# Finer score/exp hand-off on PE and ScalarE, a split denominator matmul group, and a new max-tile schedule in the attention slot loop

A Trainium2 kernel in raw Bass, reviewed for correctness before it was run.

## The reference

~~~python
import numpy as np
import jax
import jax.numpy as jnp
def _softmax(x, axis=-1):
    return jax.nn.softmax(x, axis=axis)
def _gelu(x):
    return jax.nn.gelu(x, approximate=True)
def _silu(x):
    return jax.nn.silu(x)
def _sigmoid(x):
    return jax.nn.sigmoid(x)
def _layernorm(x, axis=-1, eps=1e-05):
    m = jnp.mean(x, axis=axis, keepdims=True)
    v = jnp.var(x, axis=axis, keepdims=True)
    return (x - m) / jnp.sqrt(v + eps)
def _scatter_add(tgt, idx, src, axis=0):
    return tgt.at[idx].add(src)
def _segment_sum(src, seg, n):
    return jax.ops.segment_sum(src, seg, n)
kernel_name = 'mk_prb_d1_jaxref_r8_756402'
def setup_inputs(seed: int=0):
    np.random.seed(seed)
    _w = jnp.asarray
    def _L0_attn_setup():
        import jax, jax.numpy as jnp
        import numpy as np
        HEADS = 16
        KV_HEADS = 8
        DIMS = 64
        IN_DIMS = 128
        B, S = (2, 256)
        def rope(x):
            seq_len, dim = (x.shape[-2], x.shape[-1])
            thetas = 1.0 / 1250 ** (jnp.arange(0, dim, 2) / dim)
            ang = jnp.arange(1, seq_len + 1)[:, None] * thetas[None, :]
            cos, sin = (jnp.cos(ang), jnp.sin(ang))
            xe, xo = (x[..., ::2], x[..., 1::2])
            real = xe * cos - xo * sin
            imag = xe * sin + xo * cos
            return jnp.stack([real, imag], axis=-1).reshape(x.shape)
        key = jax.random.key(seed)
        k1, k2, k3, k4, k5 = jax.random.split(key, 5)
        q = jax.random.normal(k1, (B, S, IN_DIMS), dtype=jnp.float32)
        sd = 1.0 / np.sqrt(IN_DIMS)
        Wq = jax.random.normal(k2, (IN_DIMS, HEADS * DIMS), dtype=jnp.float32) * sd
        Wk = jax.random.normal(k3, (IN_DIMS, KV_HEADS * DIMS), dtype=jnp.float32) * sd
        Wv = jax.random.normal(k4, (IN_DIMS, KV_HEADS * DIMS), dtype=jnp.float32) * sd
        Wo = jax.random.normal(k5, (HEADS * DIMS, IN_DIMS), dtype=jnp.float32) / np.sqrt(HEADS * DIMS)
        return {'q': q, 'Wq': Wq, 'Wk': Wk, 'Wv': Wv, 'Wo': Wo}
    _L0_attn_in = _L0_attn_setup()
    def _L0_ffn_setup():
        import jax, jax.numpy as jnp
        import numpy as np
        DIM = 128
        HIDDEN = 384
        SCALE = 1.0 / 127.0
        def _dequant(w_int, dtype):
            return w_int.astype(dtype) * jnp.asarray(SCALE, dtype)
        key = jax.random.key(seed)
        k_x, k_g, k_u, k_d = jax.random.split(key, 4)
        x = jax.random.normal(k_x, (4, 256, DIM), dtype=jnp.float32)
        w_gate = jax.random.randint(k_g, (HIDDEN, DIM), -127, 128, dtype=jnp.int32)
        w_up = jax.random.randint(k_u, (HIDDEN, DIM), -127, 128, dtype=jnp.int32)
        w_down = jax.random.randint(k_d, (DIM, HIDDEN), -127, 128, dtype=jnp.int32)
        return {'x': x, 'w_gate': w_gate, 'w_up': w_up, 'w_down': w_down}
    _L0_ffn_in = _L0_ffn_setup()
    _d = {'L0_attn_q': _L0_attn_in['q'], 'L0_attn_Wq': _L0_attn_in['Wq'], 'L0_attn_Wk': _L0_attn_in['Wk'], 'L0_attn_Wv': _L0_attn_in['Wv'], 'L0_attn_Wo': _L0_attn_in['Wo'], 'L0_ffn_w_gate': _L0_ffn_in['w_gate'], 'L0_ffn_w_up': _L0_ffn_in['w_up'], 'L0_ffn_w_down': _L0_ffn_in['w_down']}
    _x0 = _d['L0_attn_q']
    _d['L0_attn_q'] = jax.random.normal(jax.random.fold_in(jax.random.key(seed), 1), (4, 1024, 128), dtype=_x0.dtype)
    del _x0
    return _d
def reference(L0_attn_q, L0_attn_Wq, L0_attn_Wk, L0_attn_Wv, L0_attn_Wo, L0_ffn_w_gate, L0_ffn_w_up, L0_ffn_w_down):
    def _L0_attn_ref(q, Wq, Wk, Wv, Wo):
        import jax, jax.numpy as jnp
        import numpy as np
        HEADS = 16
        KV_HEADS = 8
        DIMS = 64
        IN_DIMS = 128
        B, S = (2, 256)
        def rope(x):
            seq_len, dim = (x.shape[-2], x.shape[-1])
            thetas = 1.0 / 1250 ** (jnp.arange(0, dim, 2) / dim)
            ang = jnp.arange(1, seq_len + 1)[:, None] * thetas[None, :]
            cos, sin = (jnp.cos(ang), jnp.sin(ang))
            xe, xo = (x[..., ::2], x[..., 1::2])
            real = xe * cos - xo * sin
            imag = xe * sin + xo * cos
            return jnp.stack([real, imag], axis=-1).reshape(x.shape)
        batch, seq_len, in_dims = q.shape
        kv = q
        xq = rope(q @ Wq)
        xk = rope(kv @ Wk)
        xv = kv @ Wv
        xk = jnp.repeat(xk, 2, axis=-1)
        xv = jnp.repeat(xv, 2, axis=-1)
        xq = xq.reshape(batch, seq_len, HEADS, DIMS).transpose(0, 2, 1, 3)
        xk = xk.reshape(batch, seq_len, HEADS, DIMS).transpose(0, 2, 3, 1)
        xv = xv.reshape(batch, seq_len, HEADS, DIMS).transpose(0, 2, 1, 3)
        scale = (DIMS / HEADS) ** (-0.5)
        scores = jax.nn.softmax(xq @ xk * scale, axis=-1)
        out = (scores @ xv).transpose(0, 2, 1, 3).reshape(batch, seq_len, -1)
        return out @ Wo
    def _L0_ffn_ref(x, w_gate, w_up, w_down):
        import jax, jax.numpy as jnp
        import numpy as np
        DIM = 128
        HIDDEN = 384
        SCALE = 1.0 / 127.0
        def _dequant(w_int, dtype):
            return w_int.astype(dtype) * jnp.asarray(SCALE, dtype)
        wg = _dequant(w_gate, x.dtype)
        wu = _dequant(w_up, x.dtype)
        wd = _dequant(w_down, x.dtype)
        gate = jnp.einsum('bsd,hd->bsh', x, wg)
        up = jnp.einsum('bsd,hd->bsh', x, wu)
        h = jax.nn.silu(gate) * up
        return jnp.einsum('bsh,dh->bsd', h, wd)
    x = L0_attn_q
    xn = _layernorm(x, axis=-1)
    x = x + _L0_attn_ref(xn, L0_attn_Wq, L0_attn_Wk, L0_attn_Wv, L0_attn_Wo) + _L0_ffn_ref(xn, L0_ffn_w_gate, L0_ffn_w_up, L0_ffn_w_down)
    return x
_drawn_inputs = setup_inputs
def setup_inputs(seed=0):
    import zlib
    import numpy as np
    out = dict(_drawn_inputs(seed))
    spreads = {}
    factors = {'L0_attn_Wq': 8.0, 'L0_attn_Wk': 8.0, 'L0_attn_Wv': 8.0, 'L0_attn_Wo': 8.0}
    for name, (base, spread) in spreads.items():
        noise = np.random.default_rng([zlib.crc32(name.encode()), seed]).standard_normal(out[name].shape)
        drawn = base * np.exp(spread * noise) if base else spread * noise
        out[name] = jnp.asarray(drawn.astype(out[name].dtype))
    for name, factor in factors.items():
        out[name] = (out[name] * factor).astype(out[name].dtype)
    return out
~~~

## The kernel before

This version passed the check below.

~~~python
import numpy as np
import concourse.bass as bass
from concourse import mybir
from contextlib import ExitStack
B, S, D = 4, 1024, 128
HEADS, DIMS = 16, 64
E = DIMS // 2
HG = 4
G = HEADS // HG
STEPS = B * G
UNITS = 2 * STEPS
HALF = S // 2
KT = S // 128
QT = HALF // 128
HID = 384
HT = HID // 128
NT = B * S // 128
SPLIT_K = 3 * E
SCORE_K = SPLIT_K + 2
RING = 4
EPS = 1e-5
TILES = HG * QT
PACKS = 2 * 13
UNITS_B = UNITS // B
SCALE = float(np.float32(1.0 / 127.0))
AT_A = [1, 1, 1, 1, 1, 1]
AT_B = [2, 2, 1, 2, 2, 1]
def build(nc, x, tables, w_qkv, wo_even, wo_odd, w_gu, w_down, ident_in, out):
    F32, F32R, I32 = mybir.dt.float32, mybir.dt.float32r, mybir.dt.int32
    ALU, ACT, AX = mybir.AluOpType, mybir.ActivationFunctionType, mybir.AxisListType
    NW = w_qkv.shape[2]
    NB = NW // 128
    xT_dram = nc.dram_tensor("xT_scratch", (128, 2, B * S), F32, kind="Internal").ap()
    w_dram = nc.dram_tensor("w_scratch", (128, G, 2, NW), F32, kind="Internal").ap()
    y_dram = nc.dram_tensor("y_scratch", (128, NT, D), F32, kind="Internal").ap()
    ctx = ExitStack()
    with ctx:
        def keep(name, shape, dt=F32, scope=ctx):
            return scope.enter_context(nc.sbuf_tensor(name, shape, dt))
        def sem(name):
            return ctx.enter_context(nc.semaphore(name))
        ident = keep("ident", [128, 128])
        ones = keep("ones", [128, E])
        w_stage = keep("w_stage", [128, 2, NB, 128], F32R)
        x_stage = keep("x_stage", [128, 2, S], F32R)
        table = keep("table", [128, 2, 4, HALF])
        rope = keep("rope", [128, 4, HALF])
        qk_stage = keep("qk_stage", [128, 4, 2, HALF], F32R)
        v_stage = keep("v_stage", [128, KT, 128])
        v_sb = [keep(f"v{n}", [128, KT, 128]) for n in range(2)]
        wo_sum = keep("wo_sum", [128, G, D])
        wo_stage = [keep(f"wo_stage{n}", [128, D]) for n in range(2)]
        row_max = keep("row_max", [128, TILES])
        max_hl = keep("max_hl", [128, 2, TILES])
        max_rows = keep("max_rows", [2 * TILES, 128])
        o_raw = keep("o_raw", [128, HALF])
        den = keep("den", [128, HALF])
        den_inv = keep("den_inv", [128, QT, HG])
        y_part = keep("y_part", [128, HALF])
        o_norm = keep("o_norm", [128, HALF])
        y_acc = keep("y_acc", [128, KT, D])
        wgu = keep("wgu", [128, 2, 2 * HT, 128], F32R)
        wdn = keep("wdn", [128, HT, D])
        qk_pack = [None, None]
        with ExitStack() as early:
            wgu_int = keep("wgu_int", [128, 2 * HT, 128], I32, early)
            wdn_int = keep("wdn_int", [128, HT, D], I32, early)
            wo_e = keep("wo_e", [128, G, D], F32, early)
            wo_o = keep("wo_o", [128, G, D], F32, early)
            w_split = keep("w_split", [128, G, 2, NW], F32R, early)
            wgu_f = keep("wgu_f", [128, 2 * HT, 128], F32, early)
        qk_pack[0] = keep("qk_pack0", [128, 2, 2, HG, HALF], F32R)
        with ExitStack() as early:
            xn = keep("xn", [128, NT, D], F32, early)
            w_raw = keep("w_raw", [128, G, NW], F32, early)
            stats = keep("stats", [128, NT, 6], F32, early)
            mean_var = keep("mean_var", [128, NT, 2], F32, early)
            rstd = keep("rstd", [128, 4, NT], F32, early)
        with ExitStack() as early:
            x_ffn = keep("x_ffn", [128, 2, S], F32R, early)
            hidden = keep("hidden", [128, HT, HALF], F32, early)
            silu = keep("silu", [128, HALF], F32, early)
            y_ffn = keep("y_ffn", [128, KT, D], F32, early)
        qk_pack[1] = keep("qk_pack1", [128, 2, 2, HG, HALF], F32R)
        with ExitStack() as early:
            xT_hl = keep("xT_hl", [128, 2, B * S], F32, early)
        prob = keep("prob", [128, RING, HG, HALF])
        with ExitStack() as early:
            x_all = keep("x_all", [128, NT, D], F32, early)
        prob_sum = keep("prob_sum", [128, 2, HG, HALF])
        bank_o = ctx.enter_context(nc.psum_tensor("bank_o", [128, 512], F32))
        bank_m = ctx.enter_context(nc.psum_tensor("bank_m", [128, 512], F32))
        bank_s = ctx.enter_context(nc.psum_tensor("bank_s", [128, 2, 512], F32))
        scores = ctx.enter_context(nc.psum_tensor("scores", [128, 4, 512], F32))
        where = [bank_o, bank_s[:, 0, :], bank_s[:, 1, :], bank_m] + [scores[:, c, :] for c in range(4)]
        x_in, const_in, w_saved, xT_saved = sem("x_in"), sem("const_in"), sem("w_saved"), sem("xT_saved")
        wx_in, table_in, xf_in, y_saved, y_in = sem("wx_in"), sem("table_in"), sem("xf_in"), sem("y_saved"), sem("y_in")
        packed, max_packed, wo_in, out_done = sem("packed"), sem("max_packed"), sem("wo_in"), sem("out_done")
        stats_done, aggr_done, var_done, sqrt_done = sem("stats_done"), sem("aggr_done"), sem("var_done"), sem("sqrt_done")
        newton, xn_done, xT_ready, xT_hi, xT_lo = sem("newton"), sem("xn_done"), sem("xT_ready"), sem("xT_hi"), sem("xT_lo")
        w_hi, w_lo, filled, gu_f, gu_hi, gu_lo, wo_done = (sem("w_hi"), sem("w_lo"), sem("filled"), sem("gu_f"),
                                                          sem("gu_hi"), sem("gu_lo"), sem("wo_done"))
        gate_ready, up_ready, silu_done, hid_done = sem("gate_ready"), sem("up_ready"), sem("silu_done"), sem("hid_done")
        down_ready, yf_done = sem("down_ready"), sem("yf_done")
        proj_ready, rope_read, rope_done, hi_done, lo_done, v_staged = (sem("proj_ready"), sem("rope_read"),
            sem("rope_done"), sem("hi_done"), sem("lo_done"), sem("v_staged"))
        max_ready, max_read, max_hi, max_lo, maxT_ready, maxT_read = (sem("max_ready"), sem("max_read"),
            sem("max_hi"), sem("max_lo"), sem("maxT_ready"), sem("maxT_read"))
        score_ready, prob_ready, pv_done, pair_done, sum_done, den_ready = (sem("score_ready"),
            sem("prob_ready"), sem("pv_done"), sem("pair_done"), sem("sum_done"), sem("den_ready"))
        o_read, den_read, denT_ready, inv_done, inv_spread, inv_ready = (sem("o_read"), sem("den_read"),
            sem("denT_ready"), sem("inv_done"), sem("inv_spread"), sem("inv_ready"))
        o_done, y_ready, y_read, y_added = sem("o_done"), sem("y_ready"), sem("y_read"), sem("y_added")
        block = ctx.enter_context(nc.Block())
        def at_least(eng, s, n):
            if isinstance(n, int) and n <= 0:
                return
            eng.wait_ge(s, n)
        def is_first(u):
            return isinstance(u, int) and u == 0
        def pairs_of_steps(eng, body):
            body(0, False)
            with eng.Fori(1, STEPS // 2 - 1) as i:
                body(i, False)
            body(STEPS // 2 - 1, True)
        def is_second(u):
            return isinstance(u, int) and u <= 1
        def capped(n, most):
            return min(n, most) if isinstance(n, int) else n
        @block.sync
        def _(sp):
            for b in range(B):
                sp.dma_start(x_all[:, b * KT:(b + 1) * KT, :], x[b].rearrange("(n p) d -> p n d", p=128)).then_inc(x_in, 16)
            sp.dma_start(ident[:], ident_in).then_inc(const_in, 16)
            sp.dma_start(w_raw[:], w_qkv.rearrange("g p n -> p g n")).then_inc(const_in, 16)
            sp.dma_start(wgu_int[:], w_gu).then_inc(const_in, 16)
            sp.dma_start(wdn_int[:], w_down).then_inc(const_in, 16)
            sp.dma_start(wo_e[:], wo_even).then_inc(const_in, 16)
            sp.dma_start(wo_o[:], wo_odd).then_inc(const_in, 16)
            sp.dma_start(table[:], tables[0]).then_inc(table_in, 16)
            sp.wait_ge(w_hi, G)
            sp.wait_ge(w_lo, G)
            sp.dma_start(w_dram, w_split[:].bitcast(F32)).then_inc(w_saved, 16)
            sp.wait_ge(xT_hi, B * S // 512)
            sp.wait_ge(xT_lo, B * S // 512)
            sp.dma_start(xT_dram, xT_hl[:]).then_inc(xT_saved, 16)
            sp.wait_ge(w_saved, 16)
            sp.wait_ge(xT_saved, 16)
            def load_wx(g, b):
                sp.dma_start(w_stage[:].bitcast(F32).rearrange("p a c m -> p a (c m)"),
                             w_dram[:, bass.ds(g, 1), :, :].rearrange("p g a n -> p (g a) n")).then_inc(wx_in, 16)
                sp.dma_start(x_stage[:].bitcast(F32), xT_dram[:, :, bass.ds(b * S, S)]).then_inc(wx_in, 16)
            def load_tables(g):
                sp.dma_start(table[:].rearrange("p t c q -> p (t c q)"),
                             tables[bass.ds(g, 1)].rearrange("g p t c q -> p (g t c q)")).then_inc(table_in, 16)
            def pack_half(n, t):
                for h in range(HG):
                    for r, parts in enumerate((slice(0, 3, 2), slice(0, 4, 3), slice(1, 3))):
                        sp.dma_start(qk_pack[n][r * E:(r + 1) * E, :, t, h, :].bitcast(F32),
                                     qk_stage[h * E:(h + 1) * E, parts, t, :].bitcast(F32)).then_inc(packed, 16)
                sp.dma_start(v_sb[n][:, t * QT:(t + 1) * QT, :], v_stage[:, t * QT:(t + 1) * QT, :]).then_inc(packed, 16)
            def pack_max(v, n, t):
                sp.wait_ge(maxT_read, v + 1)
                sp.dma_start(qk_pack[n][SPLIT_K:SCORE_K, 0, t].bitcast(F32).rearrange("r h q -> r (h q)"),
                             max_rows[:]).then_inc(max_packed, 16)
            load_wx(0, 0)
            sp.wait_ge(lo_done, 4)
            sp.wait_ge(v_staged, 2)
            load_wx(1, 0)
            load_tables(1)
            sp.wait_ge(gu_lo, 1)
            sp.wait_ge(wo_done, 1)
            pack_half(0, 0)
            pack_half(0, 1)
            for b in range(B):
                at_least(sp, down_ready, 2 * b)
                if b == 0:
                    sp.wait_ge(xT_lo, B * S // 512)
                    sp.wait_ge(xT_ready, B * S // 512)
                sp.dma_start(x_ffn[:].bitcast(F32), xT_dram[:, :, b * S:(b + 1) * S]).then_inc(xf_in, 16)
                if b > 0:
                    sp.wait_ge(yf_done, 2 * b)
                    sp.dma_start(y_dram[:, (b - 1) * KT:b * KT, :], y_ffn[:]).then_inc(y_saved, 16)
            sp.wait_ge(yf_done, 2 * B)
            sp.dma_start(y_dram[:, (B - 1) * KT:B * KT, :], y_ffn[:]).then_inc(y_saved, 16)
            sp.wait_ge(y_saved, 16 * B)
            sp.dma_start(y_acc[:], y_dram[:, 0:KT, :]).then_inc(y_in, 16)
            pack_max(0, 0, 0)
            def store_out(b):
                sp.dma_start(out[bass.ds(b, 1)].rearrange("b (n p) d -> p (b n) d", p=128), y_acc[:]).then_inc(out_done, 16)
            def step(s, b, g, last_pair):
                n = g % 2
                if not (last_pair and n == 1):
                    at_least(sp, pv_done, 16 * s)
                if not last_pair:
                    nxt = g + 2
                    sp.wait_ge(proj_ready, 10 * s + 20)
                    sp.wait_ge(rope_done, 4 * s + 8)
                    load_wx(nxt % G, b + nxt // G)
                    load_tables(nxt % G)
                if not (last_pair and n == 1):
                    sp.wait_ge(lo_done, 4 * s + 6)
                    sp.wait_ge(v_staged, 2 * s + 3)
                    pack_half(1 - n, 0)
                sp.dma_start(wo_stage[n][:], wo_sum[:, g, :]).then_inc(wo_in, 16)
                if not (last_pair and n == 1):
                    sp.wait_ge(v_staged, 2 * s + 4)
                    sp.wait_ge(lo_done, 4 * s + 8)
                    pack_half(1 - n, 1)
                pack_max(2 * s + 1, n, 1)
                if g == 0 and not (isinstance(b, int) and b == 0):
                    sp.wait_ge(y_added, 2 * s)
                    store_out(b - 1)
                    sp.wait_ge(out_done, 16 * b)
                    sp.dma_start(y_acc[:], y_dram[:, bass.ds(b * KT, KT), :]).then_inc(y_in, 16)
                if not (last_pair and n == 1):
                    pack_max(2 * s + 2, 1 - n, 0)
            def batch(b, last):
                for g in range(G):
                    step(4 * b + g, b, g, last and g >= G - 2)
            batch(0, False)
            with sp.Fori(1, B - 1) as b:
                batch(b, False)
            batch(B - 1, True)
            sp.wait_ge(y_added, UNITS)
            store_out(B - 1)
            sp.wait_ge(out_done, 16 * B)
        @block.tensor
        def _(pe):
            mm = nc.tensor.matmul
            def project(c, w, t, s):
                cols = slice(t * HALF, (t + 1) * HALF)
                pe.wait_ge(wx_in, 32 * (s + 1))
                at_least(pe, rope_read, 4 * w + c - 3)
                for n, (a, r) in enumerate(((0, 0), (1, 0), (0, 1))):
                    last = mm(scores[:, c, :], w_stage[:, a, c, :], x_stage[:, r, cols], start=n == 0, stop=n == 2)
                last.then_inc(proj_ready, 1)
            def project_v(w, t):
                for j in range(QT):
                    at = t * HALF + j * 128
                    for n, (a, r) in enumerate(((0, 0), (1, 0), (0, 1))):
                        last = mm(bank_m[:, j * 128:(j + 1) * 128], x_stage[:, r, at:at + 128], w_stage[:, a, 4, :],
                                  start=n == 0, stop=n == 2)
                last.then_inc(proj_ready, 1)
            def max_tile(v, m, n, t):
                at_least(pe, max_read, TILES * v + m - 1)
                h = m // QT
                for c in range(2):
                    last = mm(scores[:, 2 * (m % 2) + c, :], qk_pack[n][0:SPLIT_K, 0, t, h, (m % QT) * 128:(m % QT + 1) * 128],
                              qk_pack[n][0:SPLIT_K, 1, c, h, :], start=True, stop=True)
                last.then_inc(max_ready, 1)
            def transpose_max(v):
                pe.wait_ge(max_lo, v + 1)
                nc.tensor.transpose(bank_m[0:2 * TILES, 0:128], max_hl[:].rearrange("p a m -> p (a m)"), ident[:]).then_inc(maxT_ready, 1)
            def pv(u, kt, n):
                pe.wait_ge(prob_ready, 16 * u + 2 * kt + 2)
                if kt == 0:
                    at_least(pe, o_read, u)
                for h in range(HG):
                    last = mm(bank_o[h * E:(h + 1) * E, :], v_sb[n][:, kt, h * E:(h + 1) * E], prob[:, kt % RING, h, :],
                              start=kt == 0, stop=kt == KT - 1)
                last.then_inc(pv_done, 1)
            def denominators(u, t):
                pe.wait_ge(sum_done, 5 * u + 5)
                at_least(pe, y_read, u)
                pe.wait_ge(v_staged, capped(u + 5, UNITS))
                for z, part in enumerate((prob_sum[:, t], prob[:, (KT - 1) % RING])):
                    for h in range(HG):
                        last = mm(bank_m[h * E:(h + 1) * E, :], ones[:], part[:, h, :], start=z == 0, stop=z == 1)
                last.then_inc(den_ready, 1)
            def transpose_den(u):
                pe.wait_ge(den_read, u + 1)
                for j in range(QT):
                    last = nc.tensor.transpose(bank_m[:, j * 128:(j + 1) * 128], den[:, j * 128:(j + 1) * 128], ident[:])
                last.then_inc(denT_ready, 1)
            def transpose_inv(u):
                pe.wait_ge(inv_spread, u + 1)
                for j in range(QT):
                    last = nc.tensor.transpose(bank_m[:, j * 128:(j + 1) * 128], den[:, j * 128:(j + 1) * 128], ident[:])
                last.then_inc(inv_ready, 1)
            def project_out(u, n, s):
                pe.wait_ge(o_done, u + 1)
                pe.wait_ge(wo_in, 16 * (s + 1))
                pe.wait_ge(v_staged, capped(u + 6, UNITS))
                for j in range(QT):
                    last = mm(bank_m[:, j * D:(j + 1) * D], o_norm[:, j * 128:(j + 1) * 128], wo_stage[n][:], start=True, stop=True)
                last.then_inc(y_ready, 1)
            pe.wait_ge(const_in, 16 * 6)
            for n in range(NT // 4):
                pe.wait_ge(xn_done, 4 * n + 4)
                for k in range(4):
                    last = nc.tensor.transpose(where[n][:, k * 128:(k + 1) * 128], xn[:, 4 * n + k, :], ident[:])
                last.then_inc(xT_ready, 1)
            pe.wait_ge(xT_hi, NT // 4)
            pe.wait_ge(xT_lo, NT // 4)
            for w in range(4):
                for c in range(4):
                    project(c, w, w % 2, w // 2)
                at_least(pe, v_staged, w)
                project_v(w, w % 2)
            pe.wait_ge(rope_read, 16)
            pe.wait_ge(v_staged, 4)
            pe.wait_ge(gu_lo, 1)
            pe.wait_ge(gu_hi, 1)
            pe.wait_ge(gu_f, 2)
            pe.wait_ge(packed, 16 * PACKS)
            gate_bank = [bank_o, bank_s[:, 0, :]]
            for c in range(2 * B):
                if c % 2 == 0:
                    pe.wait_ge(xf_in, 16 * (c // 2 + 1))
                    for m in range(4):
                        max_tile(0, 2 * c + m, 0, 0)
                cols = slice((c % 2) * HALF, (c % 2 + 1) * HALF)
                for m in range(HT):
                    n = c * HT + m
                    for k, (dst, q) in enumerate(((gate_bank[n % 2], m), (bank_m, HT + m))):
                        if k == 0:
                            at_least(pe, silu_done, n - 1)
                        else:
                            at_least(pe, hid_done, n)
                        for z, (a, r) in enumerate(((0, 0), (1, 0), (0, 1))):
                            last = mm(dst[:, :], wgu[:, a, q, :], x_ffn[:, r, cols], start=z == 0, stop=z == 2)
                        last.then_inc(gate_ready if k == 0 else up_ready, 1)
                pe.wait_ge(hid_done, HT * (c + 1))
                at_least(pe, yf_done, c)
                for j in range(QT):
                    for m in range(HT):
                        last = mm(bank_s[:, 1, j * D:(j + 1) * D], hidden[:, m, j * 128:(j + 1) * 128], wdn[:, m, :],
                                  start=m == 0, stop=m == HT - 1)
                last.then_inc(down_ready, 1)
            transpose_max(0)
            pe.wait_ge(yf_done, 2 * B)
            pe.wait_ge(silu_done, 2 * B * HT)
            pe.wait_ge(filled, 3)
            def slot(i, j, t, last_pair):
                u, s = 4 * i + 2 * j + t, 2 * i + j
                v, w = u + 1, u + 4
                v_n, v_t = (j, 1) if t == 0 else (1 - j, 0)
                do_max = not (last_pair and j == 1 and t == 1)
                tiles = iter(range(TILES))
                def maxima(count):
                    if do_max:
                        for _ in range(count):
                            max_tile(v, next(tiles), v_n, v_t)
                for kt in range(KT):
                    if kt == 0:
                        pe.wait_ge(max_packed, 16 * u + 16)
                        if do_max:
                            if t == 1:
                                pe.wait_ge(packed, 16 * PACKS * (s + 2))
                    for p in range(HG // 2):
                        at_least(pe, prob_ready, 16 * u + 2 * kt + p)
                        for h in (2 * p, 2 * p + 1):
                            last = mm(bank_s[:, h % 2, :],
                                      qk_pack[j][0:SCORE_K, 1, kt // QT, h, (kt % QT) * 128:(kt % QT + 1) * 128],
                                      qk_pack[j][0:SCORE_K, 0, t, h, :], start=True, stop=True)
                        last.then_inc(score_ready, 1)
                        if p == 0:
                            if kt == 0 and do_max:
                                pe.wait_ge(rope_read, capped(4 * u + 14, 4 * UNITS))
                            if kt < 6:
                                maxima(AT_A[kt])
                            elif not last_pair:
                                if kt == 6:
                                    pe.wait_ge(max_read, TILES * (v + 1))
                                project(2 * (kt - 6), w, t, s + 2)
                            if kt > 0:
                                pv(u, kt - 1, j)
                            elif not is_first(u):
                                pv(u - 1, KT - 1, j if t == 1 else 1 - j)
                    if kt == 0 and do_max:
                        pe.wait_ge(rope_read, capped(4 * u + 16, 4 * UNITS))
                    if kt < 6:
                        maxima(1)
                    if kt == 1 and not is_second(u):
                        project_out(u - 2, 1 - j, s - 1)
                    if kt == 2 and not is_first(u):
                        denominators(u - 1, 1 - t)
                    if kt == 4 and not is_first(u):
                        transpose_den(u - 1)
                    if kt == 5 and not is_first(u):
                        transpose_inv(u - 1)
                    if kt < 6:
                        maxima(AT_B[kt] - 1)
                    if kt == 6 and do_max:
                        at_least(pe, o_done, u)
                        transpose_max(v)
                    if not last_pair:
                        if kt == 6:
                            project(1, w, t, s + 2)
                        if kt == 7:
                            project(3, w, t, s + 2)
                            pe.wait_ge(maxT_read, v + 1)
                            project_v(w, t)
            def body(i, last_pair):
                for j in range(2):
                    for t in range(2):
                        slot(i, j, t, last_pair)
            pairs_of_steps(pe, body)
            pv(UNITS - 1, KT - 1, 1)
            project_out(UNITS - 2, 1, STEPS - 1)
            denominators(UNITS - 1, 1)
            transpose_den(UNITS - 1)
            transpose_inv(UNITS - 1)
            project_out(UNITS - 1, 1, STEPS - 1)
        @block.scalar
        def _(act):
            A = nc.scalar.activation
            def round_hi(c, w, t, s):
                act.wait_ge(rope_done, 2 * w + c + 1)
                at_least(act, packed, 16 * PACKS * s)
                nc.scalar.copy(qk_stage[:, 2 * c, t, :], rope[:, 2 * c, :]).then_inc(hi_done, 1)
            def stage_v(w, t, s):
                act.wait_ge(proj_ready, 5 * w + 5)
                at_least(act, packed, 16 * PACKS * s)
                nc.scalar.copy(v_stage[:, t * QT:(t + 1) * QT, :].rearrange("p n d -> p (n d)"), bank_m[:]).then_inc(v_staged, 1)
            def read_maxT(v):
                act.wait_ge(maxT_ready, v + 1)
                at_least(act, max_packed, 16 * v)
                nc.scalar.copy(max_rows[:], bank_m[0:2 * TILES, 0:128]).then_inc(maxT_read, 1)
            act.wait_ge(var_done, 1)
            A(rstd[:, 1, :], rstd[:, 0, :], ACT.Sqrt).then_inc(sqrt_done, 1)
            act.wait_ge(const_in, 16 * 6)
            for g in range(G):
                nc.scalar.copy(w_split[:, g, 0, :], w_raw[:, g, :]).then_inc(w_hi, 1)
            act.wait_ge(gu_f, 1)
            nc.scalar.copy(wgu[:, 0], wgu_f[:]).then_inc(gu_hi, 1)
            for n in range(NT // 4):
                act.wait_ge(xT_ready, n + 1)
                nc.scalar.copy(xT_hl[:, 0, n * 512:(n + 1) * 512].bitcast(F32R), where[n][:, :]).then_inc(xT_hi, 1)
            for w in range(4):
                stage_v(w, w % 2, w // 2)
                if w < 3:
                    for c in range(2):
                        round_hi(c, w, w % 2, w // 2)
            gate_bank = [bank_o, bank_s[:, 0, :]]
            for n in range(2 * B * HT):
                act.wait_ge(gate_ready, n + 1)
                at_least(act, hid_done, n)
                A(silu[:], gate_bank[n % 2][:, :], ACT.Silu).then_inc(silu_done, 1)
            read_maxT(0)
            def read_o(u):
                act.wait_ge(pv_done, 8 * u + 8)
                at_least(act, o_done, u)
                nc.scalar.copy(o_raw[:], bank_o[:]).then_inc(o_read, 1)
            def read_den(u):
                act.wait_ge(den_ready, u + 1)
                at_least(act, inv_ready, u)
                nc.scalar.copy(den[:], bank_m[:]).then_inc(den_read, 1)
            def read_y(u):
                act.wait_ge(y_ready, u + 1)
                at_least(act, y_added, u)
                nc.scalar.copy(y_part[:], bank_m[:]).then_inc(y_read, 1)
            def slot(i, j, t, last_pair):
                u, s = 4 * i + 2 * j + t, 2 * i + j
                first = is_first(u)
                staged = not (last_pair and (j, t) != (0, 0))
                for kt in range(KT):
                    if not (first and kt < RING):
                        act.wait_ge(pv_done, 8 * u + kt - 3)
                        for before, s_used, n_used in ((0, sum_done, 5 * u - 1), (1, pair_done, u), (2, sum_done, 5 * u),
                                                       (3, den_ready, u), (4, sum_done, 5 * u + 1), (5, sum_done, 5 * u + 1),
                                                       (6, sum_done, 5 * u + 2), (7, sum_done, 5 * u + 3)):
                            if before == kt:
                                act.wait_ge(s_used, n_used)
                    for p in range(HG // 2):
                        act.wait_ge(score_ready, 16 * u + 2 * kt + p + 1)
                        A(prob[:, kt % RING, 2 * p:2 * p + 2, :], bank_s[:], ACT.Exp).then_inc(prob_ready, 1)
                        at = (kt, p)
                        if at == (0, 0) and not first:
                            read_o(u - 1)
                        if at == (0, 1) and not first and staged:
                            stage_v(u + 3, 1 - t, s + 1 + t)
                        if at == (1, 0) and staged:
                            round_hi(0, u + 3, 1 - t, s + 1 + t)
                        if at == (1, 1) and staged:
                            round_hi(1, u + 3, 1 - t, s + 1 + t)
                        if at == (2, 0) and not is_second(u):
                            read_y(u - 2)
                        if at == (2, 1) and not first:
                            read_den(u - 1)
                    if kt == 6 and not (last_pair and j == 1 and t == 1):
                        read_maxT(u + 1)
            def body(i, last_pair):
                for j in range(2):
                    for t in range(2):
                        slot(i, j, t, last_pair)
            pairs_of_steps(act, body)
            read_o(UNITS - 1)
            read_y(UNITS - 2)
            read_den(UNITS - 1)
            read_y(UNITS - 1)
        @block.vector
        def _(dve):
            V = nc.vector
            def rotate(w, t, s):
                at_least(dve, lo_done, 2 * w)
                dve.wait_ge(table_in, 16 * (s + 1))
                for c in range(4):
                    dve.wait_ge(proj_ready, 5 * w + c + 1)
                    V.tensor_tensor(rope[:, c, :], scores[:, c, :], table[:, t, c, :], ALU.mult).then_inc(rope_read, 1)
                for k in range(2):
                    dve.wait_ge(rope_read, 4 * w + 2 * k + 2)
                    V.tensor_tensor(rope[:, 2 * k, :], rope[:, 2 * k, :], rope[:, 2 * k + 1, :], ALU.add).then_inc(rope_done, 1)
            def reduce_tile(v, m):
                dve.wait_ge(max_ready, TILES * v + m + 1)
                V.tensor_reduce(row_max[:, m:m + 1], scores[:, 2 * (m % 2):2 * (m % 2) + 2, :].rearrange("p c k -> p (c k)"),
                                axis=AX.X, op=ALU.max).then_inc(max_read, 1)
            def split_max(v):
                dve.wait_ge(max_read, TILES * v + TILES)
                at_least(dve, maxT_ready, v)
                V.tensor_copy(max_hl[:, 0, :].bitcast(F32R), row_max[:]).then_inc(max_hi, 1)
                dve.wait_ge(max_hi, v + 1)
                V.tensor_tensor(max_hl[:, 1, :], row_max[:], max_hl[:, 0, :], ALU.subtract).then_inc(max_lo, 1)
            V.memset(ones[:], 1.0).then_inc(filled, 1)
            dve.wait_ge(x_in, 16 * B)
            for n in range(NT):
                V.bn_stats(stats[:, n, :], x_all[:, n, :]).then_inc(stats_done, 1)
            for n in range(NT):
                dve.wait_ge(stats_done, n + 1)
                V.bn_aggr(mean_var[:, n, :], stats[:, n, :]).then_inc(aggr_done, 1)
            dve.wait_ge(aggr_done, NT)
            V.tensor_scalar(rstd[:, 0, :], mean_var[:, :, 1], EPS, None, ALU.add).then_inc(var_done, 1)
            dve.wait_ge(sqrt_done, 1)
            V.reciprocal(rstd[:, 2, :], rstd[:, 1, :]).then_inc(newton, 1)
            dve.wait_ge(newton, 1)
            V.tensor_tensor(rstd[:, 3, :], rstd[:, 2, :], rstd[:, 2, :], ALU.mult).then_inc(newton, 1)
            dve.wait_ge(newton, 2)
            V.tensor_tensor(rstd[:, 1, :], rstd[:, 3, :], rstd[:, 0, :], ALU.mult).then_inc(newton, 1)
            dve.wait_ge(newton, 3)
            V.tensor_scalar(rstd[:, 3, :], rstd[:, 1, :], -0.5, 1.5, ALU.mult, ALU.add).then_inc(newton, 1)
            dve.wait_ge(newton, 4)
            V.tensor_tensor(rstd[:, 1, :], rstd[:, 2, :], rstd[:, 3, :], ALU.mult).then_inc(newton, 1)
            dve.wait_ge(newton, 5)
            for n in range(NT):
                V.tensor_scalar(xn[:, n, :], x_all[:, n, :], mean_var[:, n, 0:1], rstd[:, 1, n:n + 1],
                                ALU.subtract, ALU.mult).then_inc(xn_done, 1)
            dve.wait_ge(const_in, 16 * 6)
            for g in range(G):
                dve.wait_ge(w_hi, g + 1)
                V.tensor_tensor(w_split[:, g, 1, :], w_raw[:, g, :], w_split[:, g, 0, :].bitcast(F32), ALU.subtract).then_inc(w_lo, 1)
            V.tensor_scalar(wgu_f[:], wgu_int[:], SCALE, None, ALU.mult).then_inc(gu_f, 1)
            V.tensor_scalar(wdn[:], wdn_int[:], SCALE, None, ALU.mult).then_inc(gu_f, 1)
            V.tensor_tensor(wo_sum[:], wo_e[:], wo_o[:], ALU.add).then_inc(wo_done, 1)
            dve.wait_ge(gu_hi, 1)
            V.tensor_tensor(wgu[:, 1], wgu_f[:], wgu[:, 0].bitcast(F32), ALU.subtract).then_inc(gu_lo, 1)
            for n in range(NT // 4):
                dve.wait_ge(xT_hi, n + 1)
                V.tensor_tensor(xT_hl[:, 1, n * 512:(n + 1) * 512], where[n][:, :], xT_hl[:, 0, n * 512:(n + 1) * 512],
                                ALU.subtract).then_inc(xT_lo, 1)
            for w in range(4):
                rotate(w, w % 2, w // 2)
            for c in range(2 * B):
                if c % 2 == 0:
                    for m in range(4):
                        reduce_tile(0, 2 * c + m)
                at_least(dve, down_ready, c)
                for m in range(HT):
                    n = c * HT + m
                    dve.wait_ge(silu_done, n + 1)
                    dve.wait_ge(up_ready, n + 1)
                    V.tensor_tensor(hidden[:, m, :], silu[:], bank_m[:], ALU.mult).then_inc(hid_done, 1)
                dve.wait_ge(down_ready, c + 1)
                at_least(dve, y_saved, 16 * (c // 2))
                V.tensor_tensor(y_ffn[:, (c % 2) * QT:(c % 2 + 1) * QT, :].rearrange("p n d -> p (n d)"), bank_s[:, 1, :],
                                x_all[:, c * QT:(c + 1) * QT, :].rearrange("p n d -> p (n d)"), ALU.add).then_inc(yf_done, 1)
            split_max(0)
            def pair_sum(u):
                dve.wait_ge(prob_ready, 16 * u + 12)
                dve.wait_ge(pv_done, 8 * u + 5)
                V.tensor_tensor(prob[:, 4 % RING], prob[:, 4 % RING], prob[:, 5 % RING], ALU.add).then_inc(pair_done, 1)
            def invert(u):
                dve.wait_ge(denT_ready, u + 1)
                V.reciprocal(den_inv[:], bank_m[:].rearrange("p (j h e) -> p j h e", j=QT, h=HG)[:, :, :, 0]).then_inc(inv_done, 1)
                dve.wait_ge(inv_done, u + 1)
                V.tensor_copy(den[:].rearrange("p (j h e) -> p j h e", j=QT, h=HG),
                              den_inv[:].unsqueeze(3).to_broadcast([128, QT, HG, E])).then_inc(inv_spread, 1)
            def normalise(u):
                dve.wait_ge(inv_ready, u + 1)
                dve.wait_ge(o_read, u + 1)
                at_least(dve, y_ready, u)
                V.tensor_tensor(o_norm[:], o_raw[:], bank_m[:], ALU.mult).then_inc(o_done, 1)
            def slot(i, j, t, last_pair):
                u = 4 * i + 2 * j + t
                do_max = not (last_pair and j == 1 and t == 1)
                if do_max:
                    for m in range(TILES):
                        reduce_tile(u + 1, m)
                        if m == 13 and not is_first(u):
                            invert(u - 1)
                    split_max(u + 1)
                else:
                    invert(u - 1)
                if not is_first(u):
                    normalise(u - 1)
                pair_sum(u)
                if not last_pair:
                    rotate(u + 4, t, 2 * i + j + 2)
            def body(i, last_pair):
                for j in range(2):
                    for t in range(2):
                        slot(i, j, t, last_pair)
            pairs_of_steps(dve, body)
            invert(UNITS - 1)
            normalise(UNITS - 1)
        @block.gpsimd
        def _(pool):
            TT = nc.gpsimd.tensor_tensor
            def split_lo(w, t):
                for k in range(2):
                    pool.wait_ge(hi_done, 2 * w + k + 1)
                    TT(qk_stage[:, 2 * k + 1, t, :], rope[:, 2 * k, :], qk_stage[:, 2 * k, t, :].bitcast(F32), ALU.subtract).then_inc(lo_done, 1)
            for w in range(3):
                split_lo(w, w % 2)
            pool.wait_ge(w_saved, 16)
            pool.wait_ge(gu_lo, 1)
            pool.wait_ge(lo_done, 6)
            nc.gpsimd.memset(qk_pack[0][SPLIT_K:SCORE_K, 1].bitcast(F32), -1.0).then_inc(filled, 1)
            pool.wait_ge(y_saved, 16 * B)
            nc.gpsimd.memset(qk_pack[1][SPLIT_K:SCORE_K, 1].bitcast(F32), -1.0).then_inc(filled, 1)
            pool.wait_ge(filled, 3)
            def add_probs(u, t):
                at_least(pool, den_ready, u - 1)
                pool.wait_ge(prob_ready, 16 * u + 4)
                TT(prob_sum[:, t], prob[:, 0], prob[:, 1], ALU.add).then_inc(sum_done, 1)
                for n, kt in enumerate((2, 3, 4, 6)):
                    if kt == 4:
                        pool.wait_ge(pair_done, u + 1)
                    else:
                        pool.wait_ge(prob_ready, 16 * u + 2 * kt + 2)
                    pool.wait_ge(sum_done, 5 * u + n + 1)
                    TT(prob_sum[:, t], prob_sum[:, t], prob[:, kt % RING], ALU.add).then_inc(sum_done, 1)
            def add_out(u, t, b):
                pool.wait_ge(y_read, u + 1)
                pool.wait_ge(y_in, 16 * b + 16)
                at_least(pool, y_added, u)
                y = y_acc[:, t * QT:(t + 1) * QT, :].rearrange("p n d -> p (n d)")
                TT(y, y_part[:], y, ALU.add).then_inc(y_added, 1)
            def slot(i, j, t, last_pair):
                u = 4 * i + 2 * j + t
                if not (last_pair and (j, t) != (0, 0)):
                    split_lo(u + 3, 1 - t)
                if not is_second(u):
                    add_out(u - 2, t, (u - 2) // UNITS_B)
                add_probs(u, t)
            def body(i, last_pair):
                for j in range(2):
                    for t in range(2):
                        slot(i, j, t, last_pair)
            pairs_of_steps(pool, body)
            add_out(UNITS - 2, 0, B - 1)
            add_out(UNITS - 1, 1, B - 1)
_INPUTS = ["x", "tables", "w_qkv", "wo_even", "wo_odd", "w_gu", "w_down", "ident_in"]
def _tables():
    f = np.float32
    def angles(dim):
        e = np.arange(0, dim, 2).astype(f) / f(dim)
        theta = f(1.0) / (np.float64(1250.0) ** e.astype(np.float64)).astype(f)
        a = (np.arange(1, S + 1).astype(f)[None, :] * theta[:, None]).astype(np.float64)
        return np.cos(a).astype(f), np.sin(a).astype(f)
    qc, qs = angles(HEADS * DIMS)
    kc, ks = angles(HEADS * E)
    p = _order().reshape(G, 128)
    half = f(0.5)
    sign = np.where(p % 2 == 0, f(-1), f(1))[:, :, None]
    t = np.stack([(qc + qs)[p] * half, (qc - qs)[p] * half, kc[p // 2], ks[p // 2] * sign], axis=2)
    t = t.reshape(G, 128, 4, 2, HALF).transpose(0, 1, 3, 2, 4)
    return np.ascontiguousarray(t.astype(f))
def _order():
    return (np.arange(HEADS)[:, None] * E + np.concatenate([np.arange(0, E, 2), np.arange(1, E, 2)])[None, :]).reshape(-1)
def kernel(**inputs):
    import concourse.bacc as bacc
    from concourse.bass_utils import run_bass_kernel_spmd
    x = np.ascontiguousarray(inputs["L0_attn_q"])
    wq, wk, wv, wo = (np.asarray(inputs[f"L0_attn_{n}"]) for n in ("Wq", "Wk", "Wv", "Wo"))
    p = _order()
    swapped = p.reshape(HEADS, 2, E // 2)[:, ::-1].reshape(-1)
    cols = [wq[:, 2 * p], wq[:, 2 * p + 1], wk[:, p], wk[:, swapped], wv]
    w_qkv = np.stack([c.reshape(D, G, 128) for c in cols], axis=2).transpose(1, 0, 2, 3).reshape(G, D, 5 * 128)
    pairs = wo.reshape(G, 128, 2, D)
    gu = np.concatenate([np.asarray(inputs["L0_ffn_w_gate"]), np.asarray(inputs["L0_ffn_w_up"])], axis=0)
    arrays = {
        "x": x,
        "tables": _tables(),
        "w_qkv": np.ascontiguousarray(w_qkv),
        "wo_even": np.ascontiguousarray(pairs[:, :, 0].transpose(1, 0, 2)),
        "wo_odd": np.ascontiguousarray(pairs[:, :, 1].transpose(1, 0, 2)),
        "w_gu": np.ascontiguousarray(gu.T.reshape(D, 2 * HT, 128)),
        "w_down": np.ascontiguousarray(np.asarray(inputs["L0_ffn_w_down"]).T.reshape(HT, 128, D).transpose(1, 0, 2)),
        "ident_in": np.eye(128, dtype=np.float32),
    }
    nc = bacc.Bacc("TRN2", target_bir_lowering=False, num_devices=1)
    args = [nc.dram_tensor(n, arrays[n].shape, mybir.dt.from_np(arrays[n].dtype), kind="ExternalInput").ap() for n in _INPUTS]
    out = nc.dram_tensor("out", (B, S, D), mybir.dt.float32, kind="ExternalOutput").ap()
    build(nc, *args, out)
    r = run_bass_kernel_spmd(nc, [arrays], core_ids=[0])
    return r.results[0]["out"]
~~~

## The change

The score banks are handed back to TensorE one at a time. Each score matmul signals `score_ready` by itself, the second head pair is exponentiated head by head, and each matmul waits only for the exp that frees its own bank. The denominator accumulation is cut in two, so the half that needs only the last `prob` slot runs before the half that waits for GpSimd's running sum, with a max tile between them. `AT_B` is rebalanced so the remaining max tiles fill the gaps, and all counts on `prob_ready` and `score_ready` move to 24 and 32 per unit.

~~~diff
--- before.py
+++ after.py
@@ -23,9 +23,9 @@
 PACKS = 2 * 13
 UNITS_B = UNITS // B
 SCALE = float(np.float32(1.0 / 127.0))
 AT_A = [1, 1, 1, 1, 1, 1]
-AT_B = [2, 2, 1, 2, 2, 1]
+AT_B = [2, 2, 2, 2, 1, 1]
 def build(nc, x, tables, w_qkv, wo_even, wo_odd, w_gu, w_down, ident_in, out):
     F32, F32R, I32 = mybir.dt.float32, mybir.dt.float32r, mybir.dt.int32
     ALU, ACT, AX = mybir.AluOpType, mybir.ActivationFunctionType, mybir.AxisListType
     NW = w_qkv.shape[2]
@@ -252,23 +252,26 @@
             def transpose_max(v):
                 pe.wait_ge(max_lo, v + 1)
                 nc.tensor.transpose(bank_m[0:2 * TILES, 0:128], max_hl[:].rearrange("p a m -> p (a m)"), ident[:]).then_inc(maxT_ready, 1)
             def pv(u, kt, n):
-                pe.wait_ge(prob_ready, 16 * u + 2 * kt + 2)
+                pe.wait_ge(prob_ready, 24 * u + 3 * kt + 3)
                 if kt == 0:
                     at_least(pe, o_read, u)
                 for h in range(HG):
                     last = mm(bank_o[h * E:(h + 1) * E, :], v_sb[n][:, kt, h * E:(h + 1) * E], prob[:, kt % RING, h, :],
                               start=kt == 0, stop=kt == KT - 1)
                 last.then_inc(pv_done, 1)
-            def denominators(u, t):
-                pe.wait_ge(sum_done, 5 * u + 5)
-                at_least(pe, y_read, u)
-                pe.wait_ge(v_staged, capped(u + 5, UNITS))
-                for z, part in enumerate((prob_sum[:, t], prob[:, (KT - 1) % RING])):
-                    for h in range(HG):
-                        last = mm(bank_m[h * E:(h + 1) * E, :], ones[:], part[:, h, :], start=z == 0, stop=z == 1)
-                last.then_inc(den_ready, 1)
+            def denominators(u, t, z):
+                if z == 0:
+                    at_least(pe, y_read, u)
+                    pe.wait_ge(v_staged, capped(u + 5, UNITS))
+                else:
+                    pe.wait_ge(sum_done, 5 * u + 5)
+                part = prob_sum[:, t] if z == 1 else prob[:, (KT - 1) % RING]
+                for h in range(HG):
+                    last = mm(bank_m[h * E:(h + 1) * E, :], ones[:], part[:, h, :], start=z == 0, stop=z == 1)
+                if z == 1:
+                    last.then_inc(den_ready, 1)
             def transpose_den(u):
                 pe.wait_ge(den_read, u + 1)
                 for j in range(QT):
                     last = nc.tensor.transpose(bank_m[:, j * 128:(j + 1) * 128], den[:, j * 128:(j + 1) * 128], ident[:])
@@ -348,14 +351,13 @@
                         if do_max:
                             if t == 1:
                                 pe.wait_ge(packed, 16 * PACKS * (s + 2))
                     for p in range(HG // 2):
-                        at_least(pe, prob_ready, 16 * u + 2 * kt + p)
                         for h in (2 * p, 2 * p + 1):
-                            last = mm(bank_s[:, h % 2, :],
-                                      qk_pack[j][0:SCORE_K, 1, kt // QT, h, (kt % QT) * 128:(kt % QT + 1) * 128],
-                                      qk_pack[j][0:SCORE_K, 0, t, h, :], start=True, stop=True)
-                        last.then_inc(score_ready, 1)
+                            at_least(pe, prob_ready, 24 * u + 3 * kt + (-1, 0, 1, 1)[h])
+                            mm(bank_s[:, h % 2, :],
+                               qk_pack[j][0:SCORE_K, 1, kt // QT, h, (kt % QT) * 128:(kt % QT + 1) * 128],
+                               qk_pack[j][0:SCORE_K, 0, t, h, :], start=True, stop=True).then_inc(score_ready, 1)
                         if p == 0:
                             if kt == 0 and do_max:
                                 pe.wait_ge(rope_read, capped(4 * u + 14, 4 * UNITS))
                             if kt < 6:
@@ -370,19 +372,21 @@
                                 pv(u - 1, KT - 1, j if t == 1 else 1 - j)
                     if kt == 0 and do_max:
                         pe.wait_ge(rope_read, capped(4 * u + 16, 4 * UNITS))
                     if kt < 6:
-                        maxima(1)
+                        maxima(min(1, AT_B[kt]))
                     if kt == 1 and not is_second(u):
                         project_out(u - 2, 1 - j, s - 1)
                     if kt == 2 and not is_first(u):
-                        denominators(u - 1, 1 - t)
+                        denominators(u - 1, 1 - t, 0)
                     if kt == 4 and not is_first(u):
                         transpose_den(u - 1)
                     if kt == 5 and not is_first(u):
                         transpose_inv(u - 1)
                     if kt < 6:
-                        maxima(AT_B[kt] - 1)
+                        maxima(max(0, AT_B[kt] - 1))
+                    if kt == 2 and not is_first(u):
+                        denominators(u - 1, 1 - t, 1)
                     if kt == 6 and do_max:
                         at_least(pe, o_done, u)
                         transpose_max(v)
                     if not last_pair:
@@ -398,9 +402,10 @@
                         slot(i, j, t, last_pair)
             pairs_of_steps(pe, body)
             pv(UNITS - 1, KT - 1, 1)
             project_out(UNITS - 2, 1, STEPS - 1)
-            denominators(UNITS - 1, 1)
+            denominators(UNITS - 1, 1, 0)
+            denominators(UNITS - 1, 1, 1)
             transpose_den(UNITS - 1)
             transpose_inv(UNITS - 1)
             project_out(UNITS - 1, 1, STEPS - 1)
         @block.scalar
@@ -463,10 +468,15 @@
                                                        (6, sum_done, 5 * u + 2), (7, sum_done, 5 * u + 3)):
                             if before == kt:
                                 act.wait_ge(s_used, n_used)
                     for p in range(HG // 2):
-                        act.wait_ge(score_ready, 16 * u + 2 * kt + p + 1)
-                        A(prob[:, kt % RING, 2 * p:2 * p + 2, :], bank_s[:], ACT.Exp).then_inc(prob_ready, 1)
+                        if p == 0:
+                            act.wait_ge(score_ready, 32 * u + 4 * kt + 2)
+                            A(prob[:, kt % RING, 0:2, :], bank_s[:], ACT.Exp).then_inc(prob_ready, 1)
+                        else:
+                            for h in (2, 3):
+                                act.wait_ge(score_ready, 32 * u + 4 * kt + h + 1)
+                                A(prob[:, kt % RING, h, :], bank_s[:, h % 2, :], ACT.Exp).then_inc(prob_ready, 1)
                         at = (kt, p)
                         if at == (0, 0) and not first:
                             read_o(u - 1)
                         if at == (0, 1) and not first and staged:
@@ -565,9 +575,9 @@
                 V.tensor_tensor(y_ffn[:, (c % 2) * QT:(c % 2 + 1) * QT, :].rearrange("p n d -> p (n d)"), bank_s[:, 1, :],
                                 x_all[:, c * QT:(c + 1) * QT, :].rearrange("p n d -> p (n d)"), ALU.add).then_inc(yf_done, 1)
             split_max(0)
             def pair_sum(u):
-                dve.wait_ge(prob_ready, 16 * u + 12)
+                dve.wait_ge(prob_ready, 24 * u + 18)
                 dve.wait_ge(pv_done, 8 * u + 5)
                 V.tensor_tensor(prob[:, 4 % RING], prob[:, 4 % RING], prob[:, 5 % RING], ALU.add).then_inc(pair_done, 1)
             def invert(u):
                 dve.wait_ge(denT_ready, u + 1)
@@ -620,15 +630,15 @@
             nc.gpsimd.memset(qk_pack[1][SPLIT_K:SCORE_K, 1].bitcast(F32), -1.0).then_inc(filled, 1)
             pool.wait_ge(filled, 3)
             def add_probs(u, t):
                 at_least(pool, den_ready, u - 1)
-                pool.wait_ge(prob_ready, 16 * u + 4)
+                pool.wait_ge(prob_ready, 24 * u + 6)
                 TT(prob_sum[:, t], prob[:, 0], prob[:, 1], ALU.add).then_inc(sum_done, 1)
                 for n, kt in enumerate((2, 3, 4, 6)):
                     if kt == 4:
                         pool.wait_ge(pair_done, u + 1)
                     else:
-                        pool.wait_ge(prob_ready, 16 * u + 2 * kt + 2)
+                        pool.wait_ge(prob_ready, 24 * u + 3 * kt + 3)
                     pool.wait_ge(sum_done, 5 * u + n + 1)
                     TT(prob_sum[:, t], prob_sum[:, t], prob[:, kt % RING], ALU.add).then_inc(sum_done, 1)
             def add_out(u, t, b):
                 pool.wait_ge(y_read, u + 1)
~~~

## The check

The check is the build for the chip, then a run in the instruction-level simulator with its race detector on. The run must end, and the outputs must be finite and agree with the reference within bounds. The ways it can end:

A. it passes
B. a data race: two accesses to the same memory (SBUF, PSUM or DRAM) that nothing orders, a PSUM bank conflict among them
C. a semaphore race: a wait that different increments can meet, or an increment or clear that is not ordered with a wait and can change what the wait sees
D. deadlock or hang: instructions wait on each other for ever, whether the build finds the cycle, the simulator stops, or the run times out
E. NaN or inf turns up in an output or on the way
F. wrong values: finite, but they differ from the reference by more than the check allows
G. a read of memory that was never written or still holds another tile's data, or an access out of bounds
H. the build refuses the kernel: no space, an operand or instruction that the hardware rules do not allow, or a check of the builder such as low-precision accumulation
I. the chip stops the program with an error

## The review, before the run

**`bank_s` hand-off (highest risk).** ScalarE now increments `prob_ready` three times per kt: heads 0–1 give 3kt+1, head 2 gives 3kt+2, head 3 gives 3kt+3. PE waits for `24 * u + 3 * kt + (-1, 0, 1, 1)[h]`.
- h=0 rewrites bank 0, last read by head 2 of the previous kt, which is count 3kt-1.
- h=1 rewrites bank 1, last read by head 3, which is 3kt.
- h=2 and h=3 need only the joint exp, 3kt+1.
- Across units, 24(u+1)-1 is head 2 of kt=7.
- At u=0, kt=0 the values -1 and 0 are skipped by `at_least`; the earlier waits on `yf_done` and `silu_done` cover both banks.

PE may now write one bank while ScalarE reads the other. The PSUM skill page states collisions per bank and quadrant, so this is legal.

**`score_ready`.** There are four increments per kt and 32 per unit. The joint exp waits for 4kt+2, the single ones for `4 * kt + h + 1`, that is +3 and +4. ScalarE is the only waiter and PE the only incrementer.

**Other `prob_ready` waiters.** All are converted:
- `pv` waits for 24u+3kt+3, a whole slot.
- `pair_sum` waits for 24u+18, which is kt 0–5.
- `add_probs` waits for 24u+6, then 3kt+3.

No 16u form is left on this semaphore.

**Split denominators.** z=0 reads `prob[:, 3]` from kt=7 of unit u-1 and no longer waits for `sum_done`. `pv(u - 1, KT - 1, ...)` at kt=0 of the same slot already waited for 24u, so the data is complete. After the loop, `pv(UNITS - 1, KT - 1, 1)` does the same.

That slot is overwritten by the exp at kt=3, which waits for `(3, den_ready, u)`. `den_ready` is raised only by z=1, after z=0 in PE order. z=1 keeps the `sum_done` wait for `prob_sum`.

**`bank_m` between z=0 and z=1.**
- Only a max tile runs on PE there, and it writes `scores`.
- `read_y` and `stage_v` are closed by the `y_read` and `v_staged` waits, now ahead of z=0.
- The normalise read is closed by `o_done`, waited for in `project_out`, or in the previous slot's kt=6 when u=1.
- `read_den` waits for `den_ready`.
- `start` on z=0 clears each quadrant once and z=1 accumulates; nothing else writes the bank.

**Max tiles and DVE order (least trusted place).** AT_A sums to 6 and the new AT_B to 10, giving 16 = TILES. Cumulative counts after each kt are 3, 6, 9, 12, 14, 16.

DVE runs `invert(u - 1)` after reducing tile 13. PE issues tile 13 at kt=4, then `transpose_den`. Tile 14 needs 13 reads and tile 15 needs 14 reads (tiles 0–13), all before `invert`. `transpose_inv` follows tile 15 and waits for `inv_spread`, which needs neither tile 14 nor tile 15. There is no cycle.

Tile 8, now ahead of z=1, needs seven reductions. DVE can make those without the denominator. Tile 0 and tile 1 still sit behind their `rope_read` waits, since AT_A[0]=1 and `min(1, AT_B[0])`=1. kt=6 starts projections only after all 16 reads.

**ScalarE cycles.** `read_o` waits for the pv issued between the two head pairs at kt=0. `read_y` waits for kt=1's `project_out`. `read_den` comes after both single exps of kt=2, so PE's z=1 does not wait on a later ScalarE step. GpSimd's sum for u-1 depends on `pair_done`, which needs only slot u-1 work.

**Ring reuse.** All `pv_done`, `pair_done` and `sum_done` waits sit before the first of the three writes to a slot. `prob_sum` reuse by `den_ready` is unchanged.

**Shapes and numerics.** The single exps are [128, 512] to [128, 512] fp32. Only the order of two addends in the denominator changes. The largest counts, 768 and 1024, are below the 6656 that `packed` already reaches. The symbolic `+ -1` is the one new expression form; negative offsets such as `kt - 3` were already in use.

Chances: A 93%, B 2%, C 1%, D 2%, E 0.3%, F 0.7%, G 0.3%, H 0.6%, I 0.1%.
Forecast: A

## The result

The version passed the check.

## Which parts matter

Each of these was run through the same check:

- the change without its part at lines 467 to 569 (from `act.wait_ge(score_ready, 16 * u + 2 * kt + p + 1)`) of the kernel before: failed with a data race ("PsumBankConflict: PSUM bank conflict (core 0): Activation READ(bank_s) and the earlier PE WRITE(bank_s) both use PSUM bank 3, partitions 0-31, and nothing orders them: the earlier instruction is PE instruction #403 and engine Activation is only synchronized with PE instructions through #402. Two engines may not access one 2048-byte PSUM bank within the same 32-partition quadrant at the same time, reads included and whether or not their bytes overlap (here partitions 0-127 on PE and 0-127 on Activation): the bank is one single-ported RAM per partition and")
- the change without its part at lines 624 to 630 (from `pool.wait_ge(prob_ready, 16 * u + 4)`) of the kernel before: failed with a data race ("RaceCondition: Single-core race (core 0) / READ(prob) without proper synchronization with prior op WRITE(prob) which is Activation instruction #59, but this READ is only synchronized with Activation instructions through #57. / Prior Instruction I-4307 : ACT Activation wait:S[score_ready]>=11 out=[dt.float32@prob_set+5120:[[8192, 128], [1, 512]]] in=[dt.float32@bank_s_set:[[1024, 128], [1, 512]], 0, 1, 0] func=ActivationFunctionType.Exp  update:S[prob_ready]++1")

## Why

**Counts on `score_ready`.** Each score matmul now carries `.then_inc(score_ready, 1)`, which gives four increments per kt and 32 per unit. The joint exp reads both banks of `bank_s`, so it must wait for the second matmul: `act.wait_ge(score_ready, 32 * u + 4 * kt + 2)`. The run without the ScalarE and `pair_sum` part decides this. There the old `16 * u + 2 * kt + p + 1` asks for 1 at u=0, kt=0, p=0, which head 0 alone satisfies. The tool reported Activation reading `bank_s` against "PE instruction #403", with Activation synchronised only "through #402". One missing matmul fits a wait that is one count too small, and a wait of `4 * kt + 1` would fail in the same way.

**Counts on `prob_ready`.** ScalarE gives three increments per kt. The run with the old GpSimd waits shows why every consumer had to move. The reported writer waited for `score_ready` >= 11, which is 32·0 + 4·2 + 2 + 1, so u=0, kt=2, h=2. Its output offset 5120 is 2·2048 + 2·512, which is ring slot 2, head 2.

The old wait for adding that slot was 16·0 + 2·2 + 2 = 6. Six increments now mean only that kt=0 and kt=1 are finished. The new `24 * u + 3 * kt + 3` asks for 9.

The first add is also too weak under the old count: 4 reaches only the joint exp of kt=1. The code explains why it was not the one reported. `split_lo(3, 1)` comes first on GpSimd and waits for `hi_done` 8. The preamble gives six of those, and the eighth is the `round_hi` after head 3 of kt=1. On ScalarE the joint exp of kt=2 follows it, then head 2 of kt=2. If that head-2 exp is #59, this `round_hi` is #57, the number in the message. An unrelated wait covered the first add.

**Return of the banks to PE.** `24 * u + 3 * kt + (-1, 0, 1, 1)[h]` names the exp that last read the bank. That is head 2 of the previous kt for bank 0, head 3 for bank 1, and this kt's joint exp for heads 2 and 3. An offset of -2 for h=0, or 0 for h=2, would let PE write a bank that an exp still reads. Not run.

**Denominator halves.** z=0 reads `prob[:, 3]` without waiting for `sum_done`. The `pv(u - 1, KT - 1, ...)` at kt=0 of the same slot already waited for 24(u-1) + 3·7 + 3 = 24u. Slot 3 is rewritten only after `(3, den_ready, u)`, and `den_ready` comes only from z=1. An increment on z=0 would have let `read_den` take half a sum. Not run.

The max tile between the halves writes `scores`, so the open group in `bank_m` is untouched. The four heads write 32 partitions each. The Trainium skill's page "PSUM — Partial Sum Buffer" says a matmul with `first_mm` clears the flags per bank and quadrant; taking `start` as that mark, each head's flags are cleared once.

**Max tiles.** The cumulative counts after kt 0 to 5 are 3, 6, 9, 12, 14 and 16, so the iterator is used up exactly. At kt=4, tiles 12 and 13 are issued and then `transpose_den`, which is what `invert` needs after DVE reduces tile 13. Tiles 14 and 15 need 13 and 14 reads, all before `invert` in DVE order.

**Not settled.** The two runs test the consumer counts on ScalarE and on GpSimd. The `pair_sum` count on DVE was left out together with the ScalarE part, and the failure reported there is ScalarE's. That count, the PE offsets, the split denominator, the `AT_B` order and the count in `pv` rest on reading plus the pass of the whole.

## On a chip

PE may now write one bank of `bank_s` while ScalarE reads the other; the Trainium skill's page "PSUM — Partial Sum Buffer" reports accesses to different banks as clean on silicon, but this kernel's run on a chip is not shown. Whether the finer hand-off saves time is also open, because it adds one ACTIVATE per kt and nothing shown times it.

## The review in hindsight

The forecast was right. The deciding step was the pass over every waiter, ending in "No 16u form is left on this semaphore". Together with the `score_ready` paragraph it covers both left-out parts, and each of those runs failed with a race from a stale count.

The review named the max tiles and DVE order as the least trusted place. Only the pass of the whole bears on that place; the failures shown are on the semaphore counts, which the review had worked out with numbers.

One small flaw is real. For the `normalise` read of `bank_m`, the review says it is closed "in the previous slot's kt=6 when u=1". In slot 0 that line is `at_least(pe, o_done, u)` with u=0, which emits no wait. The place is safe for another reason: before `denominators(0, ...)` no `normalise` has run, because the call is guarded by `if not is_first(u)` in slot 0, and `normalise(0)` in slot 1 waits for `inv_ready`, which PE raises only after that denominator. The conclusion stands, but the line cited does not order anything.

## What to carry to other kernels

When a producer is split so that it increments a semaphore more often, list every wait on that semaphore on every engine and recompute each against the new rate; both runs with a part left at the old rate failed with a race. A wait left at the old rate asks for too little and passes early, so it can show up as a race, as in both runs here. The access that is reported need not be the first weak wait, since an unrelated semaphore may cover the earlier one. When an instruction reads two PSUM banks, its waits must cover the writers of both.
